# A change to a kernel

A Trainium2 kernel in raw Bass. Each change is traced through the code before it is run; then its result is given, and at the end why.

## The inputs

From the reference program:

~~~python
kernel_name = 'mk_decoder_postln_d1_seqx_r4_c6f8db'
~~~

The reference program's inputs, by name, type and shape:

~~~text
x: float32 [1, 2048, 256]
ctx_1024: float32 [1, 1601, 256]
L0_attn_Wq: float32 [256, 1024]
L0_attn_Wkv: float32 [256, 2048]
L0_attn_Wout: float32 [1024, 256]
L0_attn_b_out: float32 [256]
L0_attn_pos_emb: float32 [64, 64]
L0_xattn_Wq: float32 [256, 256]
L0_xattn_bq: float32 [256]
L0_xattn_Wk: float32 [256, 256]
L0_xattn_bk: float32 [256]
L0_xattn_Wv: float32 [256, 256]
L0_xattn_bv: float32 [256]
L0_xattn_Wo: float32 [256, 256]
L0_xattn_bo: float32 [256]
L0_ffn_U1: float32 [256, 64]
L0_ffn_V1: float32 [64, 1024]
L0_ffn_b1: float32 [1024]
L0_ffn_U2: float32 [1024, 64]
L0_ffn_V2: float32 [64, 256]
L0_ffn_b2: float32 [256]
~~~

## The kernel

This version passes the check below. Parts that the changes do not touch are left out, as marked.

~~~python
import concourse.bass as bass
from concourse import mybir
from contextlib import ExitStack
F32 = mybir.dt.float32
F32R = mybir.dt.float32r
I16 = mybir.dt.int16
I32 = mybir.dt.int32
ALU = mybir.AluOpType
ACT = mybir.ActivationFunctionType
AX = mybir.AxisListType
N, D = 2048, 256
H, C, T = 16, 64, 64
P = 128
# ... lines 14 to 69 left out
def load_early(eng, A, loaded):
    c, parts = A["ctx_1024"][0], early_parts(A)
    eng.dma_start(parts["cx"][:, 0:MT - 1, :],
                  c[0:(MT - 1) * P, :].rearrange("(t p) d -> p t d", p=P)).then_inc(loaded, 16)
    eng.dma_start(parts["cx"][0:MR, MT - 1, :], c[(MT - 1) * P:M, :]).then_inc(loaded, 16)
    eng.dma_start(parts["Wk2"], A["L0_xattn_Wk"].rearrange("(c p) n -> p c n", p=P)).then_inc(loaded, 16)
    eng.dma_start(A["Wq2"][:, :, :], A["L0_xattn_Wq"].rearrange("(c p) n -> p c n", p=P)).then_inc(loaded, 16)
    for k in range(DC):
        eng.dma_start(parts["bk"][:, k:k + 1],
                      A["L0_xattn_bk"][k * P:(k + 1) * P].rearrange("(p a) -> p a", a=1)).then_inc(loaded, 16)
        eng.dma_start(A["bq"][:, k:k + 1],
                      A["L0_xattn_bq"][k * P:(k + 1) * P].rearrange("(p a) -> p a", a=1)).then_inc(loaded, 16)
def attention(nc, A):
    x, Wq, Wkv, pos = A["x"], A["L0_attn_Wq"], A["L0_attn_Wkv"], A["L0_attn_pos_emb"]
    ident, attn, furthest_all, started, waited = A["ident"], A["attn"], A["furthest_all"], A["ident_ready"], A["waited"]
    with ExitStack() as ctx:
# ... lines 86 to 89 left out
        def sem(name):
            return ctx.enter_context(nc.semaphore(name))
# ... lines 92 to 112 left out
        cut = sb("cut", [P, 2, W])
# ... lines 114 to 601 left out
        def _(dve):
# ... lines 603 to 670 left out
            def half_max(g, u, half):
                dve.wait_ge(bank_full, g * 4 + (u * 2 + half + 1))
                cols = slice(HALF, TAIL + 1) if half else slice(0, HALF)
                nc.vector.tensor_reduce(mx[:, u, half:half + 1], Sc[:, cols], AX.X, ALU.max).then_inc(dve_unit, 1)
# ... lines 675 to 678 left out
            def bias(g, u):
                dve.wait_ge(dve_unit, g * 2 * UNIT + (u * UNIT + UNIT))
                nc.vector.tensor_reduce(nbias[:, u:u + 1], mx[:, u, 0:3], AX.X, ALU.max,
                                        negate=True).then_inc(bias_ready, 1)
            def add_halves(g):
                dve.wait_ge(exp_done, g * 4 + 4)
                nc.vector.tensor_reduce(rowsum[:, :], sums[:, :, :], AX.X, ALU.add).then_inc(summed, 1)
# ... lines 686 to 740 left out
def general_attention(nc, A):
    x, Wq, Wkv, pos = A["x"], A["L0_attn_Wq"], A["L0_attn_Wkv"], A["L0_attn_pos_emb"]
    ident, attn, furthest_all, waited = A["ident"], A["attn"], A["furthest_all"], A["waited"]
    with ExitStack() as ctx:
# ... lines 745 to 748 left out
        def sem(name):
            return ctx.enter_context(nc.semaphore("all_" + name))
# ... lines 751 to 758 left out
        qT = sb("qT", [C, N])
# ... lines 760 to 811 left out
        def _(sp):
            with sp.If(needed(sp) > 0):
# ... lines 814 to 821 left out
                with sp.Fori(0, H) as h:
                    wait_apart(sp, slot_full, h * HEAD + X_SLOTS, waited)
                    for dst, src, lo in ((wq, Wq, 0), (wk, Wkv, 0), (wv, Wkv, H * C)):
                        sp.dma_start(dst[:, :, :], src[:, bass.ds(h * C + lo, C)]
# ... lines 826 to 830 left out
        def _(act):
            with act.If(needed(act) > 0):
                def empty(n, par, dst, src, **kw):
                    act.wait_ge(slot_full, n + 1)
                    nc.scalar.activation(dst, src, ACT.Copy, **kw).then_inc(slot_out, 1)
# ... lines 836 to 840 left out
                with act.Fori(0, H) as h:
                    base = h * HEAD + X_SLOTS
                    for b in range(N // BANK):
                        empty(base + b, b % 2, qT[:, b * BANK:(b + 1) * BANK], ring[b % 2][0:C, :],
# ... lines 845 to 850 left out
                    with act.Fori(0, NT) as t:
                        u = h * NT + t
                        act.wait_ge(slot_out, h * HEAD + t * 4 + (X_SLOTS + PROJ))
                        nc.scalar.activation(q_now[:, :], qT[:, bass.ds(t * P, P)], ACT.Copy).then_inc(q_ready, 1)
# ... lines 855 to 925 left out
        def _(dve):
            nc.vector.tensor_reduce(satrow[:, :], furthest_all[:, :], AX.X, ALU.max).then_inc(sat_done, 1)
            dve.wait_ge(sat_turned, 1)
            nc.vector.tensor_reduce(satone[:, :], out[0:1, 0:P], AX.X, ALU.max).then_inc(sat_done, 1)
            dve.wait_ge(sat_done, 2)
            nc.vector.tensor_scalar(flag[:, :], satone[:, :], SATURATED, None, ALU.is_gt).then_inc(flag_ready, 1)
            with dve.If(needed(dve) > 0):
# ... lines 933 to 940 left out
                with dve.Fori(0, H) as h:
                    with dve.Fori(0, NT) as t:
# ... lines 943 to 966 left out
                            wait_apart(dve, pieced, at + 2, piece_waited)
                        nc.vector.tensor_tensor(enc[:, :], Sc[:, :], enc[:, :], ALU.add).then_inc(stepped, 1)
                        after(u, 6)
                        nc.vector.tensor_reduce(nbias[:, :], enc[:, :], AX.X, ALU.max, negate=True)\
                            .then_inc(bias_ready, 1)
                        wait_apart(dve, out_full, u + 1, waited)
                        nc.vector.reciprocal(rsum[:, :], out[:, C:VW]).then_inc(rsum_done, 1)
                        wait_apart(dve, rsum_done, u + 1, waited)
                        nc.vector.tensor_scalar(attn[:, t, bass.ds(h * C, C)], out[:, 0:C], rsum[:, 0:1],
                                                None, ALU.mult).then_inc(out_read, 1)
def cross_and_ffn(nc, A, out):
    with ExitStack() as ctx:
        def sb(name, shape, dt=F32):
            return ctx.enter_context(nc.sbuf_tensor(name, shape, dt))
        def pb(name, shape, dt=F32):
            return ctx.enter_context(nc.psum_tensor(name, shape, dt))
        def sem(name):
            return ctx.enter_context(nc.semaphore(name))
        ident, attn, started, waited = A["ident"], A["attn"], A["ident_ready"], A["waited"]
        KI = H * C // P
        R, FF = A["L0_ffn_U1"].shape[1], A["L0_ffn_V1"].shape[1]
        FC = FF // P
        EPS = 1e-5
        Wout = sb("Wout", [P, KI, D])
        Wq2, bq = A["Wq2"], A["bq"]
        WqT = sb("WqT", [P, DC, D])
        WqR = sb("WqR", [P, DC, D])
        WkT = sb("WkT", [P, DC, D])
        Wqk = sb("Wqk", [P, DC, D])
        bqk = sb("bqk", [P, DC])
        Wv2 = sb("Wv2", [P, DC, D])
        Wo2 = sb("Wo2", [P, DC, D])
        U1 = sb("U1", [P, DC, R])
        V1 = sb("V1", [P, FF // 2])
        b1 = sb("b1", [P, FC])
        U2 = sb("U2", [P, FC, R])
        V2 = sb("V2", [P, D])
        WvT = sb("WvT", [P, DC, D])
        Wvo = sb("Wvo", [P, DC, D])
        bvT = sb("bvT", [P, DC, P])
        bvo = sb("bvo", [P, D])
        b_out = sb("b_out", [P, D])
        bv = sb("bv", [P, D])
        bo = sb("bo", [P, D])
        b2 = sb("b2", [P, D])
        early = early_parts(A)
        cx, Wk2, bk = early["cx"], early["Wk2"], early["bk"]
        cxT = sb("cxT", [P, DC, M])
        K2T = sb("K2T", [P, DC, M])
        Vx = sb("Vx", [P, MT, D + 1])
        at = sb("at", [P, KI * P])
        atT = sb("atT", [P, KI, P])
        xin = sb("xin", [P, D])
        xb = sb("xb", [P, D])
        y1 = sb("y1", [P, D])
        y2 = sb("y2", [P, D])
        y3 = sb("y3", [P, D])
        x1 = sb("x1", [P, D])
        x1q = sb("x1q", [P, D])
        x1b = sb("x1b", [P, 2, D])
        x1T = sb("x1T", [P, DC, P])
        pr = sb("pr", [P, M])
        prT = sb("prT", [P, MT, P])
        x2 = sb("x2", [P, D])
        x2b = sb("x2b", [P, D])
        x2T = sb("x2T", [P, DC, P])
        pT = sb("pT", [P, P])
        hT = sb("hT", [P, FC, P])
        qT = sb("qT", [P, P])
        res = sb("res", [P, D])
        st6 = sb("st6", [P, 3, 6])
        mv = sb("mv", [P, 3, 2])
        ve = sb("ve", [P, 3])
        rstd = sb("rstd", [P, 3])
        half = sb("half", [P, 1])
        mx = sb("mx2", [P, 4])
        nbias = sb("nbias2", [P, 1])
        rs = sb("rs2", [P, 1])
        Sc = pb("Sc2", [P, 4 * BANK])
        ring = [pb(f"ring2{i}", [P, BANK]) for i in range(2)]
        acc = pb("acc", [P, BANK])
        misc = pb("misc", [P, BANK])
        loaded = sem("loaded")
        LOADS = 21
        ctx_in = A["ctx_in"]
        at_in = sem("at_in")
        xin_in = sem("xin_in")
        const2 = sem("const2")
        slot_full = sem("slot_full2")
        slot_out = sem("slot_out2")
        misc_full = sem("misc_full")
        misc_read = sem("misc_read")
        s_full = sem("s_full")
        maxed = sem("maxed")
        bias_ready = sem("bias_ready2")
        exp_done = sem("exp_done2")
        acc_full = sem("acc_full")
        rs_done = sem("rs_done")
        y2_done = sem("y2_done")
        xb_done = sem("xb_done")
        stat_done = sem("stat_done")
        var_done = sem("var_done")
        eps_done = sem("eps_done")
        rstd_done = sem("rstd_done")
        x1_done = sem("x1_done")
        x1q_done = sem("x1q_done")
        ones_in = sem("ones_in")
        keyed = sem("keyed")
        x2_done = sem("x2_done")
        res_done = sem("res_done")
        x1b_done = sem("x1b_done")
# ... lines 1078 to 1085 stand in the diff
            return {name: k for k, name in enumerate(n for n, s in order if s in stages)}
        def stages_of(t):
            if isinstance(t, int):
                return "X" if t < 0 else "XY" if t == 0 else "YZ" if t == NT - 1 else "XYZ"
            return "XYZ"
        VSLOTS = [(0, 1), (1, 1)] + [(2 * k, 2) for k in range(1, MT // 2)] + [(MT - 1, 1)]
        FUSED = 4 * len(MB) + 4
        FIRST_TILE = FUSED + 4
        CTX_SLOTS = FIRST_TILE + len(VSLOTS)
        def bank_of(base, k):
            return (base + k) % 2 if isinstance(base, int) else k % 2
        def at_iteration(order, t, before):
            n = {s: len([1 for _, q in order if q == s]) for s in "XYZ"}
            if isinstance(t, int) and t <= 0:
                return before + (n["X"] if t == 0 else 0)
            return before + 2 * n["X"] + n["Y"] + (n["X"] + n["Y"] + n["Z"]) * (t - 1)
        def end_of(order, before):
            n = {s: len([1 for _, q in order if q == s]) for s in "XYZ"}
            return at_iteration(order, NT - 1, before) + n["Y"] + n["Z"]
        block = ctx.enter_context(nc.Block())
        @block.sync
        def _(sp):
            for dst, name in ((Wv2, "L0_xattn_Wv"), (Wout, "L0_attn_Wout"),
                              (Wo2, "L0_xattn_Wo"), (U1, "L0_ffn_U1"), (U2, "L0_ffn_U2")):
                sp.dma_start(dst[:, :, :], A[name].rearrange("(c p) n -> p c n", p=P)).then_inc(loaded, 16)
            for i in range(2):
                rows = slice(i * R, (i + 1) * R)
                sp.dma_start(V1[rows, :], A["L0_ffn_V1"][:, i * FF // 2:(i + 1) * FF // 2]).then_inc(loaded, 16)
                sp.dma_start(V2[rows, :], A["L0_ffn_V2"]).then_inc(loaded, 16)
            for f in range(FC):
                sp.dma_start(b1[:, f:f + 1],
                             A["L0_ffn_b1"][f * P:(f + 1) * P].rearrange("(p a) -> p a", a=1)).then_inc(loaded, 16)
            for dst, name in ((b_out, "L0_attn_b_out"), (bv, "L0_xattn_bv"), (bo, "L0_xattn_bo"),
                              (b2, "L0_ffn_b2")):
                sp.dma_start(dst[:, :], A[name].rearrange("(a n) -> a n", a=1).broadcast_to([P, D]))\
                    .then_inc(loaded, 16)
            def load(t):
                sp.dma_start(at[:, :], attn[:, t, :]).then_inc(at_in, 16)
                sp.dma_start(xin[:, :], A["x"][0, bass.ds(t * P, P), :]).then_inc(xin_in, 16)
            def store(t):
                wait_apart(sp, res_done, t + 1, waited)
                sp.dma_start(out[0, bass.ds(t * P, P), :], res[:, :]).then_inc(stored, 16)
            load(0)
            def reload(t):
                a1 = numbered(ORDER, stages_of(t))["atT1"]
                first = isinstance(t, int) and t < 0
                base = FIRST_TILE if first else at_iteration(ORDER, t, CTX_SLOTS)
                wait_apart(sp, slot_full, base + a1 + 1, waited)
                wait_apart(sp, xb_done, t + 2, waited)
                load(t + 2)
            reload(-1)
            reload(0)
            with sp.Fori(1, NT - 2) as t:
                reload(t)
                store(t - 1)
            store(NT - 3)
            store(NT - 2)
            store(NT - 1)
            sp.wait_ge(stored, NT * 16)
        @block.gpsimd
        def _(pool):
            nc.gpsimd.memset(half[:, :], -0.5).then_inc(const2, 1)
            pool.wait_ge(const2, 1)
            nc.gpsimd.memset(Vx[:, :, D:D + 1], 1.0).then_inc(const2, 1)
            pool.wait_ge(const2, 2)
            pool.wait_ge(loaded, LOADS * 16)
            pool.wait_ge(slot_out, FUSED + 4)
            nc.gpsimd.tensor_tensor(bo[:, :], bo[:, :], bvo[:, :], ALU.add).then_inc(const2, 1)
            pool.wait_ge(const2, 3)
            def inverse_deviation(k, norm):
                wait_apart(pool, var_done, k + 1, waited)
                nc.gpsimd.tensor_scalar(ve[:, norm:norm + 1], mv[:, norm, 1:2], EPS, 1.0,
                                        ALU.add, ALU.mult).then_inc(eps_done, 1)
                pool.wait_ge(eps_done, k + 1)
                nc.gpsimd.tensor_tensor(rstd[:, norm:norm + 1], ve[:, norm:norm + 1], half[:, :],
                                        ALU.pow).then_inc(rstd_done, 1)
            def input_residual(t):
                pool.wait_ge(xin_in, t * 16 + 16)
                if not (isinstance(t, int) and t == 0):
                    pool.wait_ge(misc_read, at_iteration(MISC, t - 2, 0)
                                 + numbered(MISC, stages_of(t - 2))["Wout"] + 1)
                nc.gpsimd.tensor_tensor(xb[:, :], xin[:, :], b_out[:, :], ALU.add).then_inc(xb_done, 1)
            def body(t, X=True, Z=True):
                s = numbered(NORM, ("X" if X else "") + ("Z" if Z else ""))
                base = at_iteration(NORM, t, 0)
                if Z:
                    inverse_deviation(base + s["x2"], 1)
                    pool.wait_ge(x2_done, t)
                    nc.gpsimd.tensor_tensor(x2b[:, :], x2[:, :], b2[:, :], ALU.add).then_inc(x2b_done, 1)
                if X:
                    input_residual(t + 1)
                    inverse_deviation(base + s["x1"], 0)
                    pool.wait_ge(x1_done, t + 2)
                    nc.gpsimd.tensor_tensor(x1b[:, (t + 1) % 2, :], x1[:, :], bo[:, :], ALU.add)\
                        .then_inc(x1b_done, 1)
                if Z:
                    inverse_deviation(base + s["x3"], 2)
            body(-1, Z=False)
            body(0, Z=False)
            with pool.Fori(1, NT - 1) as t:
                body(t)
            body(NT - 1, X=False)
            base = end_of(NORM, 0)
            inverse_deviation(base, 1)
            pool.wait_ge(x2_done, NT)
            nc.gpsimd.tensor_tensor(x2b[:, :], x2[:, :], b2[:, :], ALU.add).then_inc(x2b_done, 1)
            inverse_deviation(base + 1, 2)
        @block.scalar
        def _(act):
            act.wait_ge(const2, 2)
            act.wait_ge(ctx_in, EARLY * 16)
            def empty(n, dst, src, func=ACT.Copy, par=None, **kw):
                act.wait_ge(slot_full, n + 1)
                nc.scalar.activation(dst, src(ring[par]), func, **kw).then_inc(slot_out, 1)
            def square(r):
                return r[:, :].rearrange("p (c n) -> p c n", n=D)
            empty(0, WqT[:, :, :], square, par=0)
            empty(1, WkT[:, :, :], square, par=1)
            n = 2
            for c in range(DC):
                for lo, w in MB:
                    empty(n, cxT[:, c, lo:lo + w], lambda r: r[:, 0:w], par=n % 2)
                    n += 1
                if c == 0:
                    empty(n, Wqk[:, :, :], square, par=n % 2)
                    empty(n + 1, bqk[:, :], lambda r: r[:, 0:DC], par=(n + 1) % 2)
                    n += 2
            for c in range(DC):
                for lo, w in MB:
                    empty(n, K2T[:, c, lo:lo + w], lambda r: r[:, 0:w], ACT.Identity, par=n % 2,
                          bias=bqk[:, c:c + 1])
                    n += 1
            empty(n, WvT[:, :, :], lambda r: r[:, :].rearrange("p (c n) -> p c n", n=D), par=n % 2)
            empty(n + 1, bvT[:, :, :], lambda r: r[:, 0:DC * P].rearrange("p (c n) -> p c n", n=P), par=(n + 1) % 2)
            empty(n + 2, Wvo[:, :, :], lambda r: r[:, :].rearrange("p (c n) -> p c n", n=D), par=n % 2)
            empty(n + 3, bvo[:, :], lambda r: r[:, 0:D], par=(n + 1) % 2)
            n += 4
            def body(t, stages, entry=True, rest=True):
                s = numbered(ORDER, stages)
                base = at_iteration(ORDER, t, CTX_SLOTS) if stages != "Z" else end_of(ORDER, CTX_SLOTS)
                if not rest:
                    base = FIRST_TILE
                def out_of(name, dst, src, func=ACT.Copy, **kw):
                    empty(base + s[name], dst, src, func, par=bank_of(base, s[name]), **kw)
                def chunks(r):
                    return r[:, 0:DC * P].rearrange("p (c q) -> p c q", q=P)
                def quad(r):
                    return r[:, :].rearrange("p (c q) -> p c q", q=P)
                if "X" in stages and entry:
                    for j in range(2):
                        out_of(f"atT{j}", atT[:, 4 * j:4 * j + 4, :], quad)
                if "Y" in stages:
                    act.wait_ge(bias_ready, t + 1)
                    nc.scalar.activation(pr[:, :], Sc[:, 0:M], ACT.Exp, bias=nbias[:, 0:1]).then_inc(exp_done, 1)
                if "Z" in stages:
                    out_of("x2T", x2T[:, :, :], chunks)
                if "Y" in stages:
                    for j in range(2):
                        out_of(f"prT{j}", prT[:, 4 * j:4 * j + 4, :], quad)
                if "Z" in stages:
                    out_of("pT", pT[:, :], lambda r: r[:, 0:P])
                if "Y" in stages:
                    out_of("prT2", prT[:, 8:12, :], quad)
                    out_of("prT3", prT[0:MR, 12, :], lambda r: r[0:MR, 0:P])
                if "Z" in stages:
                    for i in range(2):
                        k = s[f"h{i}"]
                        act.wait_ge(slot_full, base + k + 1)
                        for j in range(4):
                            f = 4 * i + j
                            last = nc.scalar.activation(hT[:, f, :], ring[bank_of(base, k)][:, j * P:(j + 1) * P],
                                                        ACT.Gelu_apprx_tanh, bias=b1[:, f:f + 1])
# ... lines 1258 to 1267 stand in the diff
            for lo, k in VSLOTS:
                rows = MR if lo + k == MT else P
                empty(n, Vx[0:rows, lo:lo + k, 0:D],
                      lambda r: r[0:rows, 0:k * D].rearrange("p (t d) -> p t d", d=D), par=n % 2)
                n += 1
            body(-1, "X", entry=False)
            body(0, "XY")
            with act.Fori(1, NT - 1) as t:
                body(t, "XYZ")
            body(NT - 1, "YZ")
            body(NT, "Z")
        @block.tensor
        def _(pe):
            pe.wait_ge(ctx_in, EARLY * 16)
            def done(last):
                last.then_inc(slot_full, 1)
            for n, W in enumerate((Wq2, Wk2)):
                for e in range(DC):
                    for c in range(DC):
                        last = nc.tensor.transpose(ring[n][:, e * D + c * P:e * D + (c + 1) * P],
                                                   W[:, c, e * P:(e + 1) * P], ident[:, :])
                done(last)
            n = 2
            for c in range(DC):
                for b, (lo, w) in enumerate(MB):
                    pe.wait_ge(slot_out, n - 1)
                    for j in range((w + P - 1) // P):
                        rows = min(P, w - j * P)
                        last = nc.tensor.transpose(ring[n % 2][:, j * P:j * P + rows],
                                                   cx[0:rows, 4 * b + j, c * P:(c + 1) * P], ident[0:rows, 0:rows])
                    done(last)
                    n += 1
                if c == 0:
                    pe.wait_ge(keyed, DC + 1)
                    pe.wait_ge(slot_out, n - 1)
                    for k in range(DC):
                        for e in range(DC):
                            last = nc.tensor.matmul(ring[n % 2][:, k * D:(k + 1) * D], WkT[:, e, k * P:(k + 1) * P],
                                                    WqR[:, e, :], start=e == 0, stop=e == DC - 1)
                    done(last)
                    pe.wait_ge(slot_out, n)
                    for k in range(DC):
                        for e in range(DC):
                            last = nc.tensor.matmul(ring[(n + 1) % 2][:, k:k + 1], WqR[:, e, k * P:(k + 1) * P],
                                                    bk[:, e:e + 1], start=e == 0, stop=e == DC - 1)
                    done(last)
                    n += 2
            pe.wait_ge(slot_out, n)
            for c in range(DC):
                for lo, w in MB:
                    pe.wait_ge(slot_out, n - 1)
                    for k in range(DC):
                        last = nc.tensor.matmul(ring[n % 2][:, 0:w], Wqk[:, k, c * P:(c + 1) * P],
                                                cxT[:, k, lo:lo + w], start=k == 0, stop=k == DC - 1)
                    done(last)
                    n += 1
            pe.wait_ge(loaded, LOADS * 16)
            pe.wait_ge(slot_out, n - 1)
            for e in range(DC):
                for c in range(DC):
                    last = nc.tensor.transpose(ring[n % 2][:, e * D + c * P:e * D + (c + 1) * P],
                                               Wv2[:, c, e * P:(e + 1) * P], ident[:, :])
            done(last)
            pe.wait_ge(slot_out, n)
            for e in range(DC):
                last = nc.tensor.transpose(ring[(n + 1) % 2][:, e * P:(e + 1) * P], bv[:, e * P:(e + 1) * P],
                                           ident[:, :])
            done(last)
            pe.wait_ge(slot_out, n + 1)
            for c in range(DC):
                for e in range(DC):
                    last = nc.tensor.matmul(ring[n % 2][:, c * D:(c + 1) * D], WvT[:, e, c * P:(c + 1) * P],
                                            Wo2[:, e, :], start=e == 0, stop=e == DC - 1)
            done(last)
            pe.wait_ge(slot_out, n + 2)
            for e in range(DC):
                last = nc.tensor.matmul(ring[(n + 1) % 2][:, 0:D], bvT[:, e, :], Wo2[:, e, :],
                                        start=e == 0, stop=e == DC - 1)
            done(last)
            n += 4
            def body(t, stages, entry=True, rest=True):
                s = numbered(ORDER, stages)
                base = at_iteration(ORDER, t, CTX_SLOTS) if stages != "Z" else end_of(ORDER, CTX_SLOTS)
                if not rest:
                    base = FIRST_TILE
                m = numbered(MISC, stages)
                mbase = at_iteration(MISC, t, 0) if stages != "Z" else end_of(MISC, 0)
                def slot(name):
                    pe.wait_ge(slot_out, base + s[name] - 1)
                    return ring[bank_of(base, s[name])]
                def into_misc(name):
                    if isinstance(mbase, int) and mbase + m[name] == 0:
                        return
                    pe.wait_ge(misc_read, mbase + m[name])
                def filled(name):
                    pe.wait_ge(slot_out, base + s[name] + 1)
                def two_transposes(name, src):
                    r = slot(name)
                    for c in range(DC):
                        last = nc.tensor.transpose(r[:, c * P:(c + 1) * P], src[:, c * P:(c + 1) * P], ident[:, :])
                    done(last)
                def scores(b):
                    lo, w = MB[b]
                    for c in range(DC):
                        last = nc.tensor.matmul(Sc[:, lo:lo + w], x1T[:, c, :], K2T[:, c, lo:lo + w],
                                                start=c == 0, stop=c == DC - 1)
                    last.then_inc(s_full, 1)
                def four_transposes(name, src, first, count=4, last_rows=P):
                    r = slot(name)
                    for j in range(count):
                        lo = (first + j) * P
                        w = last_rows if j == count - 1 else P
                        last = nc.tensor.transpose(r[0:w, j * P:(j + 1) * P], src[:, lo:lo + w], ident[:, :])
                    done(last)
                X, Y, Z = (q in stages for q in "XYZ")
                if Y:
                    if not (isinstance(t, int) and t == 0):
                        pe.wait_ge(exp_done, t)
                    pe.wait_ge(slot_out, base)
                    scores(0)
                if Y:
                    scores(1)
                if X and entry:
                    pe.wait_ge(at_in, t * 16 + 32)
                    for j in range(2):
                        four_transposes(f"atT{j}", at, 4 * j)
                if Y:
                    scores(2)
                    scores(3)
                if X and entry:
                    filled("atT1")
                    into_misc("Wout")
                    for k in range(KI):
                        last = nc.tensor.matmul(misc[:, 0:D], atT[:, k, :], Wout[:, k, :],
                                                start=k == 0, stop=k == KI - 1)
                    last.then_inc(misc_full, 1)
                if Z:
                    pe.wait_ge(x2_done, t)
                    two_transposes("x2T", x2)
                if Y:
                    pe.wait_ge(exp_done, t + 1)
                    four_transposes("prT0", pr, 0)
                    four_transposes("prT1", pr, 4)
                if Z:
                    r = slot("pT")
                    filled("x2T")
                    for c in range(DC):
                        for i in range(2):
                            last = nc.tensor.matmul(r[i * R:(i + 1) * R, 0:P], U1[:, c, :], x2T[:, c, :],
                                                    start=c == 0, stop=c == DC - 1)
                    done(last)
                if Y:
                    four_transposes("prT2", pr, 8)
                    four_transposes("prT3", pr, 12, 1, MR)
                def weighted(tiles):
                    for k in tiles:
                        rows = MR if k == MT - 1 else P
                        last = nc.tensor.matmul(acc[:, 0:D + 1], prT[0:rows, k, :], Vx[0:rows, k, :],
                                                start=k == 0, stop=k == MT - 1)
                    return last
                if Y:
                    filled("prT1")
                    if not (isinstance(t, int) and t == 0):
                        pe.wait_ge(y2_done, t)
                    weighted(range(8))
                if Z:
                    filled("pT")
                    r = [slot(f"h{i}") for i in range(2)]
                    for j in range(4):
                        for i in range(2):
                            rows = slice(i * R, (i + 1) * R)
                            last = nc.tensor.matmul(r[i][:, j * P:(j + 1) * P], V1[rows, j * P:(j + 1) * P],
                                                    pT[rows, :], start=True, stop=True)
                    last.then_inc(slot_full, 2)
                if Y:
                    filled("prT3")
# ... lines 1444 to 1452 stand in the diff
                    for j in range(FC // 2):
                        for i in range(2):
                            f = i * FC // 2 + j
                            last = nc.tensor.matmul(r[i * R:(i + 1) * R, 0:P], U2[:, f, :], hT[:, f, :],
                                                    start=j == 0, stop=j == FC // 2 - 1)
                    done(last)
                if Z:
                    filled("qT")
                    into_misc("V2")
                    last = nc.tensor.matmul(misc[:, 0:D], qT[:, :], V2[:, :], start=True, stop=True)
                    last.then_inc(misc_full, 1)
            pe.wait_ge(ones_in, 1)
            body(-1, "X", rest=False)
            n += 2
            for lo, m in VSLOTS:
                pe.wait_ge(slot_out, n - 1)
                for j in range(m):
                    rows = MR if lo + j == MT - 1 else P
                    at0 = (lo + j) * P
                    for k in range(DC):
                        last = nc.tensor.matmul(ring[n % 2][0:rows, j * D:(j + 1) * D], cxT[:, k, at0:at0 + rows],
                                                Wvo[:, k, :], start=k == 0, stop=k == DC - 1)
                done(last)
                n += 1
            assert n == CTX_SLOTS + 2
            body(-1, "X", entry=False)
            body(0, "XY")
            with pe.Fori(1, NT - 1) as t:
                body(t, "XYZ")
            body(NT - 1, "YZ")
            body(NT, "Z")
        @block.vector
        def _(dve):
            def summed_up(mk, y, residual):
                dve.wait_ge(misc_full, mk + 1)
                nc.vector.tensor_tensor(y[:, :], misc[:, 0:D], residual, ALU.add).then_inc(misc_read, 1)
                dve.wait_ge(misc_read, mk + 1)
            def moments(k, which, y):
                nc.vector.bn_stats(st6[:, which, :], y[:, :]).then_inc(stat_done, 1)
                wait_apart(dve, stat_done, k + 1, waited)
                nc.vector.bn_aggr(mv[:, which, :], st6[:, which, :]).then_inc(var_done, 1)
            def scaled(k, which, y, dst, signal, width=D):
                dve.wait_ge(rstd_done, k + 1)
                nc.vector.tensor_scalar(dst[:, 0:width], y[:, 0:width], mv[:, which, 0:1], rstd[:, which:which + 1],
                                        ALU.subtract, ALU.mult).then_inc(signal, 1)
            def body(t, stages):
                X, Y, Z = (q in stages for q in "XYZ")
                s = numbered(NORM, stages)
                last_z = stages == "Z"
                base = end_of(NORM, 0) if last_z else at_iteration(NORM, t, 0)
                m = numbered(MISC, stages)
                mbase = end_of(MISC, 0) if last_z else at_iteration(MISC, t, 0)
                if Z:
                    dve.wait_ge(y2_done, t)
                    moments(base + s["x2"], 1, y2)
                if Y:
                    dve.wait_ge(s_full, t * 4 + 1)
                    bank_max(0)
                if Z:
                    scaled(base + s["x2"], 1, y2, x2, x2_done)
                if Y:
                    for b in range(1, 4):
                        dve.wait_ge(s_full, t * 4 + (b + 1))
                        bank_max(b)
                    dve.wait_ge(maxed, t * 4 + 4)
                    nc.vector.tensor_reduce(nbias[:, 0:1], mx[:, :], AX.X, ALU.max, negate=True)\
                        .then_inc(bias_ready, 1)
                if X:
                    dve.wait_ge(xb_done, t + 2)
                    summed_up(mbase + m["Wout"], y1, xb[:, :])
                    moments(base + s["x1"], 0, y1)
                    if not (isinstance(t, int) and t < 0):
                        dve.wait_ge(x1b_done, t + 1)
                    scaled(base + s["x1"], 0, y1, x1q, x1q_done, D - 1)
                    scaled(base + s["x1"], 0, y1, x1, x1_done)
                if Y:
                    dve.wait_ge(acc_full, t + 1)
                    nc.vector.reciprocal(rs[:, :], acc[:, D:D + 1]).then_inc(rs_done, 1)
                    dve.wait_ge(rs_done, t + 1)
                    dve.wait_ge(x1b_done, t + 1)
                    nc.vector.scalar_tensor_tensor(y2[:, :], acc[:, 0:D], rs[:, 0:1], x1b[:, t % 2, :],
                                                   ALU.mult, ALU.add).then_inc(y2_done, 1)
                if Z:
                    dve.wait_ge(x2b_done, t)
                    summed_up(mbase + m["V2"], y3, x2b[:, :])
                    moments(base + s["x3"], 2, y3)
                    if not (isinstance(t, int) and t == 1):
                        dve.wait_ge(stored, (t - 1) * 16)
                    scaled(base + s["x3"], 2, y3, res, res_done)
            def bank_max(b):
                lo, w = MB[b]
                nc.vector.tensor_reduce(mx[:, b:b + 1], Sc[:, lo:lo + w], AX.X, ALU.max).then_inc(maxed, 1)
            nc.vector.memset(x1q[:, D - 1:D], 1.0).then_inc(ones_in, 1)
            dve.wait_ge(ctx_in, EARLY * 16)
            dve.wait_ge(slot_out, 1)
# ... lines 1548 to 1551 left out
            dve.wait_ge(loaded, LOADS * 16)
            body(-1, "X")
# ... lines 1554 to 1558 left out
            body(NT, "Z")
# ... lines 1560 to 1583 left out
_INS = ["x", "ctx_1024", "L0_attn_Wq", "L0_attn_Wkv", "L0_attn_Wout", "L0_attn_b_out", "L0_attn_pos_emb",
        "L0_xattn_Wq", "L0_xattn_bq", "L0_xattn_Wk", "L0_xattn_bk", "L0_xattn_Wv", "L0_xattn_bv", "L0_xattn_Wo",
        "L0_xattn_bo", "L0_ffn_U1", "L0_ffn_V1", "L0_ffn_b1", "L0_ffn_U2", "L0_ffn_V2", "L0_ffn_b2"]
# ... lines 1587 to 1601 left out
~~~

## The check

Each version is built for the chip and then run in the instruction-level simulator with its race detector on. The run must end, and the outputs must be finite and agree with the reference within bounds. A version can fail by a data race, a semaphore race, a deadlock, NaN or inf, wrong values, a read of memory that it has not written, or a refusal by the build. The simulator fills memory that was never written with NaN and refuses most reads of bytes that still belong to an earlier tile.

## Change 1, to the kernel above

~~~diff
--- before.py
+++ after.py
@@ -1078,8 +1078,8 @@
         x2b_done = sem("x2b_done")
         stored = sem("stored")
         ORDER = [("atT0", "X"), ("atT1", "X"), ("x2T", "Z"), ("prT0", "Y"), ("prT1", "Y"),
-                 ("pT", "Z"), ("prT2", "Y"), ("prT3", "Y"), ("h0", "Z"), ("h1", "Z"), ("x1T", "X"),
-                 ("qT", "Z")]
+                 ("pT", "Z"), ("prT2", "Y"), ("prT3", "Y"), ("h0", "Z"), ("h1", "Z"), ("qT", "Z"),
+                 ("x1T", "X")]
         MISC = [("Wout", "X"), ("V2", "Z")]
         NORM = [("x2", "Z"), ("x1", "X"), ("x3", "Z")]
         def numbered(order, stages):
@@ -1258,10 +1258,10 @@
                         last.then_inc(slot_out, 1)
                 if not rest:
                     return
+                if "Z" in stages:
+                    out_of("qT", qT[:, :], lambda r: r[:, 0:P])
                 if "X" in stages:
                     out_of("x1T", x1T[:, :, :], chunks)
-                if "Z" in stages:
-                    out_of("qT", qT[:, :], lambda r: r[:, 0:P])
             act.wait_ge(loaded, LOADS * 16)
             body(-1, "X", rest=False)
             n += 2
@@ -1444,9 +1444,6 @@
                     weighted(range(8, MT)).then_inc(acc_full, 1)
                 if not rest:
                     return
-                if X:
-                    pe.wait_ge(x1q_done, t + 2)
-                    two_transposes("x1T", x1q)
                 if Z:
                     r = slot("qT")
                     filled("h1")
~~~

### Trace

1. The diff, hunk by hunk.
 - Hunk 1 swaps the last two entries of `ORDER`: `qT` (Z) now precedes `x1T` (X). This renumbers ring slots, and so `slot_full`/`slot_out` counts and `ring` banks, wherever both stages are present.
 - Hunk 2, ACT `body`: the evacuation of `qT` now comes before that of `x1T`.
 - Hunk 3, PE `body`: removes `if X:`, `pe.wait_ge(x1q_done, t + 2)` and `two_transposes("x1T", x1q)`. The hunk header goes from 9 lines to 6, and no line is added.

2. Numbering under the new order. For stages "X" the names are atT0=0, atT1=1, x1T=2. For "XY" they are atT0, atT1, prT0..prT3 and x1T=6. For "XYZ" qT=10 and x1T=11. "YZ" and "Z" contain no X, so qT keeps its number there. The counts of X, Y and Z entries stay 3, 4 and 5, so `at_iteration` and `end_of` return the same bases as before. ACT's emission order agrees with the new numbers. Hunks 1 and 2 are consistent with each other.

3. Does PE still fill the slot called x1T? The removed call sat between `if not rest: return` and the Z block with `r = slot("qT")`. After that block the printed PE code has `filled("qT")`, `into_misc("V2")`, one matmul into `misc`, and `last.then_inc(misc_full, 1)`. The body ends there, and the next line is `pe.wait_ge(ones_in, 1)`. No third hunk line reinserts the transposes after the V2 matmul. In the printed PE program x1T appears otherwise only as the moving side's partner in `scores`, where it is read. So nothing increments `slot_full` for slot x1T.

4. Constants for the first trip. `prT3` covers tile 12, so MT = 13, and `scores` uses four entries of `MB`. FUSED = 4*4 + 4 = 20 and FIRST_TILE = 24. `VSLOTS` has 2 + 5 + 1 = 8 entries, so CTX_SLOTS = 32. The PE assertion `n == CTX_SLOTS + 2` gives 34 and still holds, since it is outside the change.

5. PE up to that point. Slots 0 to 23 are the context and fused weights. `body(-1, "X", rest=False)` fills 24 and 25 (`atT0`, `atT1`), then writes `misc` and returns. The V loop fills 26 to 33. `slot_full` is now 34. `body(-1, "X", entry=False)` has X true but `entry` false, Y and Z false, and with the block removed it issues nothing. `slot_full` stays at 34.

6. ACT over the same stretch. It empties slots 0 to 33, so `slot_out` reaches 34. `body(-1, "X", entry=False)` then has base = at_iteration(ORDER, -1, 32) = 32 and runs `out_of("x1T", ...)`, that is `empty(34, ...)`, which waits `slot_full >= 35`. The count is 34, so this wait needs one more increment from PE.

7. Can PE supply it from the next body? `body(0, "XY")` has base = 32 + 3 = 35. Its first instruction under Y is `pe.wait_ge(slot_out, base)`, so `slot_out >= 35`; the `exp_done` wait is skipped for t = 0. Only ACT increments `slot_out`, and it holds at 34 behind the wait of step 6. PE waits on ACT and ACT waits on PE. Each queue handles its waits in program order, so neither goes past.

8. The other queues. DVE's `body(-1, "X")` gets `misc_full` from the early Wout group and produces x1q and x1, so `x1q_done` does rise, but no instruction of PE consumes it now. DVE's body for t = 0 then needs `s_full >= 1`, which comes from `scores(0)`, never issued. SP's `reload(-1)` waits `slot_full >= 26` and passes; later `reload(0)` needs 35 + 1 + 1 = 37 and stops. Pool passes `body(-1)` and in `body(0)` waits for the t = 0 norm. Nobody outside PE adds to `slot_full`.

9. Could another fault be met first? Before slot 34 every printed instruction, bank and count is as it was; the changed numbers begin only with tile stages. The loss of the `x1q_done` wait exposes no read, because the reader went with it. A stale read of `x1T` by `scores(0)` would need PE past its `slot_out >= 35` wait, which never happens. No race or unwritten read comes ahead.

10. Weighing: the reorder is coherent in `ORDER` and ACT, but PE drops the x1T transposes instead of moving them. The forecast is a certain deadlock on every schedule, at ACT `slot_full >= 35` against PE `slot_out >= 35`, before the first attention scores of the cross block.

Verdict before the run: it deadlocks (chance of passing: 2 in 100).

### Result

The version deadlocked.

~~~text
DeadlockException: Deadlock detected!
simulate(): machine quiescent with 35 timeline(s) still parked — deadlock:
  core 0 I-15129: parked on SemWait { wait: SyncWait { sync_type: semaphore, id: 165, ant_name: Some("slot_full2"), wait_mode: sem_ge_imm, wait_value: Some(37), wait_reg: None }, receive_overhead_ns: 0 }
  core 0 I-15209: parked on SemWait { wait: SyncWait { sync_type: semaphore, id: 178, ant_name: Some("var_done"), wait_mode: sem_ge_imm, wait_value: Some(2), wait_reg: None }, receive_overhead_ns: 8 }
  core 0 I-15374: parked on SemWait { wait: SyncWait { sync_type: semaphore, id: 165, ant_name: Some("slot_full2"), wait_mode: sem_ge_imm, wait_value: Some(35), wait_reg: None }, receive_overhead_ns: 8 }
[cut]
~~~

## Trying a fix

Steps 3, 6 and 7 found this fault. `slot_full2` 35 is ACT's `x1T` wait, 37 is SP's `reload(0)`, and `var_done` 2 is Pool's `body(0)`; PE's `slot_out2` 35 is not in the printed part. The repair restores the transposes after `qT`.

~~~diff
--- before.py
+++ after.py
@@ -1459,4 +1459,7 @@
                     last = nc.tensor.matmul(misc[:, 0:D], qT[:, :], V2[:, :], start=True, stop=True)
                     last.then_inc(misc_full, 1)
+                if X:
+                    pe.wait_ge(x1q_done, t + 2)
+                    two_transposes("x1T", x1q)
             pe.wait_ge(ones_in, 1)
             body(-1, "X", rest=False)
~~~

PE now fills slot 34, so ACT can raise `slot_out` to 35. In XYZ, `qT` takes slot 10 and `x1T` slot 11, on the bank that h1 has left; the base stays even. The new risk is a cycle through V2, but its `misc_read` wait needs only DVE's Wout read, and `x1q` comes before DVE's Y and Z work. The next `scores(0)` waits for the `x1T` evacuation, so success is likely. Chance of passing: 95 in 100.

The patched version passed the check.

The run confirms that the block at the end of PE's `body` cures the deadlock, and the check found no second fault; the patched version was not run on a chip. The forecast's "`x1q` comes before DVE's Y and Z work" is false: the y2 moments, bank maxima, x2 and `nbias` precede it. By the printed code the transposes could also stand between the U2 group and `filled("qT")`, since the slot numbers stay in order there.

## Why change 1 failed

The deciding rule comes from the code: for each slot that ACT empties, PE must raise `slot_full` by one (`h0` and `h1` share one increment of 2), and within a tile body the slots come in the order that `ORDER` gives. Before the change, PE's `if X:` block supplied slot 34, and its place before the qT block matched x1T's number. A chip would hang too, since the Trainium skill's page "Debugging Trainium Hangs" names unsatisfiable semaphore waits as a cause.

The trace in hindsight. The forecast of a deadlock was right. Step 3 decided it, by finding that no hunk line reinserts the transposes, and steps 5 to 7 turned that into the cycle. The constants of step 4 hold when recounted, and the message confirms ACT's stop of step 6 and the stops of SP and Pool in step 8. PE's own wait is not in the printed part of the message, so it rests on the code. The patched version bears out step 2 as well: the reorder in `ORDER` and ACT was sound and stays as it is.

To carry over. When a reorder renumbers slots shared by a producer and a consumer queue, check that each block removed from one queue reappears there at its new place, and count the increments against the consumer's waits.
